# A change to a kernel

A Trainium2 kernel in raw Bass. Each change is traced through the code before it is run; then its result is given, and at the end why.

## The kernel

This version passes the check below. Parts that the changes do not touch are left out, as marked.

~~~python
import math
from contextlib import ExitStack
import concourse.bass as bass
from concourse import mybir
from concourse.alu_op_type import AluOpType as ALU
F32 = mybir.dt.float32
U32 = mybir.dt.uint32
I32 = mybir.dt.int32
ACT = mybir.ActivationFunctionType
AX = mybir.AxisListType.X
P = 128
LN_EPS = 1e-5
TOP_K = 8
NOWHERE = 1 << 15
GONE = -3.0e38
BANKS = 8
RING = 4
RESULTS = 8
ORDER_A = [
    (0, "pre", "ctxT", "dve"), (1, "post", "va1", "dve"), (2, "pre", "k0", "act"), (2, "post", "wo", "dve"),
    (4, "pre", "k1", "act"), (4, "pre", "xT", "dve"), (5, "pre", "q", "dve"), (5, "post", "lnT", "act"),
    (6, "pre", "v2", "dve"), (6, "post", "h_in", "act"), (8, "post", "gate_f", "act"), (9, "own", "r0", "act"),
    (11, "post", "gate_g", "act"), (12, "own", "va0", "dve"), (13, "own", "r1", "act"), (15, "pre", "v01", "dve"),
    (15, "post", "gate_i", "act"),
]
ORDER_C = [
    (1, "post", "va1", "dve"), (2, "own", "v11", "act"), (2, "post", "wo", "dve"), (2, "own", "v12", "act"),
    (3, "pre", "k0", "dve"), (4, "own", "v10", "act"), (4, "pre", "k2", "dve"), (5, "post", "lnT", "act"),
    (5, "pre", "k4", "dve"), (6, "pre", "k1", "act"), (6, "pre", "k3", "dve"), (7, "own", "r0", "act"),
    (8, "post", "router", "dve"), (9, "pre", "k5", "act"), (9, "pre", "xT", "dve"), (10, "own", "va0", "dve"),
    (11, "post", "shared_up", "act"), (11, "pre", "k7", "dve"), (11, "pre", "q0", "act"), (12, "pre", "v00", "dve"),
    (12, "pre", "v01", "act"), (13, "pre", "v02", "act"), (13, "post", "rank", "dve"), (14, "pre", "q1", "act"),
    (14, "pre", "k6", "dve"), (15, "own", "r1", "act"), (15, "post", "shared_down", "dve"),
]
def wait(eng, sem, value):
    if isinstance(value, int) and value <= 0:
        return
    eng.wait_ge(sem, value)
def wait_apart(eng, sem, value, spare):
    wait(eng, sem, value)
    if not isinstance(value, int):
        eng.tensor_copy(spare[:, 0:1], spare[:, 1:2])
# ... lines 43 to 58 left out
class Lanes:
    def __init__(self, order, n_seq):
        self.order, self.n_seq = order, n_seq
        self.lane = {name: lane for _, _, name, lane in order}
        self.n = {(lane, k): sum(x[1] == k and x[3] == lane for x in order)
                  for lane in set(self.lane.values()) for k in ("pre", "post", "own")}
    def before(self, i, name):
        lane = self.lane[name]
        pre, post, own = (self.n[lane, k] for k in ("pre", "post", "own"))
        const = isinstance(i, int)
        if const and i < 0:
            base, has = 0, {"pre"}
        elif const and i == 0:
            base, has = pre, {"pre", "own"}
        elif const and i == self.n_seq:
            base, has = self.n_seq * (pre + own) + (i - 1) * post, {"post"}
# ... lines 75 to 78 left out
        for _, kind, x, of in self.order:
# ... lines 80 to 88 left out
    def run(self, hooks, i, h, par, first=False, last=False):
        for slot, kind, name, _ in self.order:
            if (h is not None and slot != h) or name not in hooks:
                continue
            if (kind == "post" and first) or (kind == "pre" and last):
                continue
            if h is None and kind != ("pre" if first else "post"):
                continue
            j = i + {"pre": 1, "post": -1, "own": 0}[kind]
            hooks[name](j, par if kind == "own" else 1 - par, self.before(i, name))
# ... lines 99 to 113 left out
    NB, NQ, _ = t["x"].shape
    E = t["L1_ffn_W_up"].shape[0]
    cap = -(-NB * NQ // P) * P + P
    tiles = (TOP_K * NB * NQ + (P - 1) * E) // P
    return cap, -(-tiles // 16) * 16
def allocate(nc, es, t):
    def sb(name, shape):
        return es.enter_context(nc.sbuf_tensor(name, shape, F32))
    NB, NQ, D = t["x"].shape
    H = 16
# ... lines 124 to 126 left out
    w = dict(
        ident=sb("ident", [P, P]),
# ... lines 129 to 138 left out
        earlier=sb("earlier", [P, P]),
# ... lines 140 to 147 left out
    NB, NQ, D = t["x"].shape
# ... lines 149 to 162 left out
        NB, NQ, D = t["x"].shape
# ... lines 164 to 168 left out
def load_sequence(sp, t, to, j, par, x_free=None, ctx_free=None):
    if x_free:
        x_free()
    sp.dma_start(to.xt[par][:], seq(t["x"], j)).then_inc(to.x_in[par], 16)
# ... lines 173 to 177 left out
    rows = ctx[bass.ds(j, 1)].rearrange("o k d -> (o k) d")
    sp.dma_start(to.ctxn[par][:, :full, :], rows[:full * P].rearrange("(c p) d -> p c d", p=P)).then_inc(to.ctx_in[par], 16)
    sp.dma_start(to.ctxn[par][:NK - full * P, full, :], rows[full * P:]).then_inc(to.ctx_in[par], 16)
def setup(nc, t, w, bank, first):
    NB, NQ, D = t["x"].shape
    H, CC = 16, D // P
    DK0 = D // H
    E = t["L1_ffn_W_up"].shape[0]
    with ExitStack() as es:
        def sb(name, shape):
            return es.enter_context(nc.sbuf_tensor(name, shape, F32))
        def sem(name):
            return es.enter_context(nc.semaphore(name))
# ... lines 191 to 193 left out
        more = sem("more_consts")
# ... lines 195 to 216 left out
        columns = [
            (w["bq0"], "L0_xattn_bq"), (w["bk0"], "L0_xattn_bk"), (w["gate_bias"][:, 0, :], "L0_ffn_bf"),
            (w["gate_bias"][:, 1, :], "L0_ffn_bi"), (w["gate_bias"][:, 2, :], "L0_ffn_bc"), (in_c, "L0_ffn_in_c"),
        ]
        n_loads = len(loads) + len(columns)
        EARLY = 6
        with nc.Block() as block:
# ... lines 224 to 235 left out
            def _(pool):
                ident = w["ident"]
                nc.gpsimd.memset(ident[:], 0.0).then_inc(consts, 1)
# ... lines 239 to 259 left out
            def _(pe):
# ... lines 261 to 267 left out
                ident = w["ident"]
# ... lines 269 to 327 left out
def layer0_phase(nc, t, w, bank, arriving, x1pre_d, ctxT_d, rows_d):
    x, ctx = t["x"], t["ctx_512"]
    NB, NQ, D = x.shape
    NK = ctx.shape[1]
    H, CC = 16, D // P
    DK = D // H
    KEYS = key_chunks(NK)
    KC = len(KEYS)
# ... lines 336 to 338 left out
    uses = Lanes(ORDER_A, NB)
    s_bank, pt_bank = bank[0:4], bank[4:6]
    lane_bank = {"dve": bank[6], "act": bank[7]}
    ident, g_tanh = w["ident"], w["g_tanh"]
    LEAD = 4
    RING = 8
    PT_RING = 16
# ... lines 346 to 362 left out
    for one, other in (("ctxT", "k0"), ("ctxT", "k1"), ("ctxT", "v01"), ("ctxT", "v2"), ("xT", "q"), ("va1", "wo"), ("wo", "lnT"),
                       ("lnT", "gate_f"), ("lnT", "gate_i"), ("lnT", "gate_g"), ("lnT", "h_in")):
        assert place(one) < place(other)
    last_post = later("gate_f", "gate_i", "gate_g", "h_in")
    with ExitStack() as es:
        def sb(name, shape):
            return es.enter_context(nc.sbuf_tensor(f"{name}_0", shape, F32))
        def sem(name):
            return es.enter_context(nc.semaphore(f"{name}_0"))
# ... lines 372 to 386 left out
        prob = sb("prob", [NQ, RING, KC * P])
        pT = sb("pT", [P, PT_RING, KC * NQ])
# ... lines 389 to 394 left out
        scored, maxed, exped = sem("scored"), sem("maxed"), sem("exped")
        turned, kept_dve, kept_act = sem("turned"), sem("kept_dve"), sem("kept_act")
# ... lines 397 to 401 left out
        def wait_kept(eng, i, n):
            by_dve, by_act = kept(i, n)
            wait(eng, kept_dve, by_dve)
            wait(eng, kept_act, by_act)
        def freed(eng, j, name):
            wait(eng, lane_free[uses.lane[name]], uses.out(j, name))
        with nc.Block() as block:
# ... lines 409 to 450 left out
            def _(pe):
                def scores(i, par, g):
                    wait(pe, exped, H * i + 4 * g)
# ... lines 454 to 458 left out
                    for r in range(4):
                        rows = slice(32 * r, 32 * r + 32)
                        pe.matmul(s_bank[r][:NQ, :NK], qT[par][rows, g // 2, g % 2, :], kT[par][rows, g // 2, :],
                                  start=True, stop=True).then_inc(scored, 1)
                def turn(i, n):
                    wait_kept(pe, i, n - 1)
                    pe.wait_ge(exped, H * i + n + 1)
                    for c in range(KC):
                        mm = pe.transpose(pt_bank[n % 2][:, c * NQ:(c + 1) * NQ],
                                          prob[:, n % RING, c * P:(c + 1) * P], ident[:NQ, :NQ])
                    mm.then_inc(turned, 1)
# ... lines 470 to 516 left out
                def v(name, cs):
                    def f(j, par, n):
                        misc = lane(name, n)
                        for a, c in enumerate(cs):
                            k, size = KEYS[c]
# ... lines 522 to 596 left out
            def full(eng, lane, n):
                eng.wait_ge(lane_full[lane], n + 1)
                return lane_bank[lane]
            def room_in_pT(eng, i, n):
                wait(eng, lane_full["dve"], uses.out(i - 1, f"va{n // 8}"))
            @block.scalar
            def _(act):
                def exponentials(i, par, n):
# ... lines 605 to 608 left out
                    wait(act, turned, H * i + n + 1 - RING)
                    nc.scalar.activation(prob[:, n % RING, :NK], s_bank[r][:NQ, :NK], ACT.Exp, bias=nmax[:, r:r + 1],
                                         accum_out=rsum[:, par, h:h + 1]).then_inc(exped, 1)
                def keep_turned(i, n):
                    act.wait_ge(turned, H * i + n + 1)
                    room_in_pT(act, i, n)
                    nc.scalar.copy(pT[:, n % PT_RING, :], pt_bank[n % 2][:, :KC * NQ]).then_inc(kept_act, 1)
                def keep_lnT(p, par, n):
                    misc = full(act, "act", n)
                    nc.scalar.copy(flat(x1T[:]), misc[:, :CC * NQ]).then_inc(lane_free["act"], 1)
# ... lines 619 to 624 left out
                def inverse(v):
                    def f(p, par, n):
                        misc = full(act, "act", n)
                        freed(act, p - 1, f"va{v}")
                        nc.scalar.copy(rT[:, v, :], misc[:, :NQ]).then_inc(lane_free["act"], 1)
# ... lines 630 to 639 left out
                def h_into(p, par, n):
                    misc = full(act, "act", n)
                    wait(act, stored, 16 * p)
                    nc.scalar.copy(stage[:, D:2 * D], misc[:NQ, :D]).then_inc(lane_free["act"], 1)
# ... lines 644 to 648 left out
                def next_exponentials(i, par, n, last):
                    if n + 4 < H:
                        exponentials(i, par, n + 4)
                    elif not last:
                        exponentials(i + 1, 1 - par, n + 4 - H)
# ... lines 654 to 671 left out
            def _(dve):
# ... lines 673 to 676 left out
                def keep_turned(i, n):
                    dve.wait_ge(turned, H * i + n + 1)
                    room_in_pT(dve, i, n)
                    nc.vector.tensor_copy(pT[:, n % PT_RING, :], pt_bank[n % 2][:, :KC * NQ]).then_inc(kept_dve, 1)
                def inverse(i, par, v):
                    heads = slice(H // NV * v, H // NV * (v + 1))
                    dve.wait_ge(exped, H * i + H // NV * (v + 1))
# ... lines 684 to 686 left out
                    nc.vector.tensor_copy(rexp[:, v, :].rearrange("q (h d) -> q h d", d=DK),
                                          rinv[:, heads].unsqueeze(2).to_broadcast([NQ, H // NV, DK])).then_inc(expanded, 1)
# ... lines 689 to 720 left out
                def keep_v(cs):
                    def f(j, par, n):
# ... lines 723 to 726 left out
                        for a, c in enumerate(cs):
                            size = KEYS[c][1]
# ... lines 729 to 819 left out
            def _(pool):
# ... lines 821 to 831 left out
                nc.gpsimd.memset(prob[:, :, NK:], 0.0).then_inc(padded, 1)
                nc.gpsimd.memset(nowhere[:], 0.0).then_inc(nowhere_made, 1)
                pool.wait_ge(nowhere_made, 1)
                nc.gpsimd.memset(nowhere[:, D:D + 1], float(NB * NQ * TOP_K)).then_inc(nowhere_made, 1)
# ... lines 836 to 851 left out
def layer1_phase(nc, t, w, bank, x1pre_d, ctxT_d, rows_d, x3_d, wdn, wup, table_d, table, beyond, all_landed, in_wq):
    x, ctx = t["x"], t["ctx_512"]
    NB, NQ, D = x.shape
    NK = ctx.shape[1]
    H, CC = 16, D // P
    DK = t["L1_xattn_Wq"].shape[1] // H
    PAIRS = H * DK // P
    KEYS = key_chunks(NK)
    KC = len(KEYS)
# ... lines 861 to 864 left out
    uses = Lanes(ORDER_C, NB)
    s_bank, pt_bank = bank[0:4], bank[4:6]
    lane_bank = {"dve": bank[6], "act": bank[7]}
    ident, g_tanh = w["ident"], w["g_tanh"]
    RING = 8
    PT_RING = 12
# ... lines 871 to 883 left out
    for one, other in ([("xT", "q0"), ("xT", "q1"), ("va1", "wo"), ("wo", "lnT"), ("lnT", "router"), ("lnT", "shared_up"),
                        ("router", "rank"), ("shared_up", "shared_down"), ("r0", "va0")]):
# ... lines 886 to 890 left out
    with ExitStack() as es:
        def sb(name, shape):
            return es.enter_context(nc.sbuf_tensor(f"{name}_1", shape, F32))
        def sem(name):
            return es.enter_context(nc.semaphore(f"{name}_1"))
# ... lines 896 to 900 left out
        h_in, xln, xT = in_wup([NQ, D]), in_wup([NQ, D]), in_wup([P, CC, NQ])
        kT, qT, ctxT = (kT0, kT1), (qT0, qT1), (ctxT0, ctxT1)
        prob = in_wup([NQ, RING, KC * P])
        vals = in_wup([P, KC, H * DK])
        rexp = in_wup([NQ, PER * DK])
        assert 2 * PAIRS * (NK + NQ) + 2 * NK + 2 * D + CC * NQ + RING * KC * P > E // 4 * 3 * D
# ... lines 907 to 911 left out
        pT = sb("pT", [P, PT_RING, KC * NQ])
# ... lines 913 to 918 left out
        placing, w8 = sb("placing", [NQ, 2 + TOP_K, E]), sb("w8", [NQ, 2 * TOP_K])
        slot_w = sb("slot_w", [NQ, TOP_K])
        ids = es.enter_context(nc.sbuf_tensor("ids", [NQ, TOP_K], U32))
        numbers = es.enter_context(nc.sbuf_tensor("numbers", [NQ, TOP_K], I32))
        rows = sb("rows", [NQ, TOP_K, D + 2])
        rows_last = flat(pT[:])[:NQ, :TOP_K * (D + 2)].rearrange("q (k d) -> q k d", k=TOP_K)
        ids_last, slot_w_last = in_wq([NQ, TOP_K]).bitcast(U32), in_wq([NQ, TOP_K])
# ... lines 926 to 928 left out
        tiles_i, tiles = in_wq([P, 2, E]).bitcast(I32), in_wq([P, E])
        upto, picked, ahead, more = (in_wq([P, E]) for _ in range(4))
# ... lines 931 to 933 left out
        overlaps = flat(pT[:])[:, TOP_K * (D + 2):TOP_K * (D + 2) + CH * P]
# ... lines 935 to 938 left out
        scored, maxed, exped = sem("scored"), sem("maxed"), sem("exped")
        turned, kept_dve, kept_act = sem("turned"), sem("kept_dve"), sem("kept_act")
        inverted, expanded = sem("inverted"), sem("expanded")
        lane_full, lane_free = ({lane: sem(f"{lane}_lane_{a}") for lane in lane_bank} for a in ("full", "free"))
        x_stats, x_rstd, x_normed, xres_ready = sem("x_stats"), sem("x_rstd"), sem("x_normed"), sem("xres_ready")
        y_stats, y_rstd, y_normed = sem("y_stats"), sem("y_rstd"), sem("y_normed")
        spare_set, prob_padded = sem("spare_set"), sem("prob_padded")
        h_in_ready, h_ready, x2_ready = sem("h_in_ready"), sem("h_ready"), sem("x2_ready")
        routed, sig_exp, kept_rows = sem("routed"), sem("sig_exp"), sem("kept_rows")
        placed, scattered, shared, shared_exp = sem("placed"), sem("scattered"), sem("shared"), sem("shared_exp")
        wdn_in, numbered, renumbered, weighted = sem("wdn_in"), sem("numbered"), sem("renumbered"), sem("weighted")
        def wait_kept(eng, i, n):
            by_dve, by_act = kept(i, n)
            wait(eng, kept_dve, by_dve)
            wait(eng, kept_act, by_act)
        def freed(eng, j, name):
            wait(eng, lane_free[uses.lane[name]], uses.out(j, name))
        def all_freed(eng, j, *names):
            for of in lane_bank:
                mine = [name for name in names if uses.lane[name] == of]
                if mine:
                    freed(eng, j, later(*mine))
        with nc.Block(no_gpsimd_drain=True) as block:
            @block.sync
            def _(sp):
                def load(j, par):
# ... lines 965 to 967 left out
                    all_freed(sp, j - 2, *(f"k{p}" for p in range(PAIRS)), *(f"v0{c}" for c in range(KC)))
                    all_freed(sp, j - 2, *(f"v1{c}" for c in range(KC)))
# ... lines 970 to 994 left out
                sp.wait_ge(turned, H * NB)
# ... lines 996 to 1008 left out
            def _(pe):
                def scores(i, par, g):
                    wait(pe, exped, H * i + 4 * g)
                    all_freed(pe, i, f"q{g // 2}", f"k{2 * g}", f"k{2 * g + 1}")
                    for r in range(4):
                        rows_of = slice(DK * (r % 2), DK * (r % 2) + DK)
# ... lines 1015 to 1027 stand in the diff
                def other_lane(name, j, before):
                    if uses.lane[before] != uses.lane[name]:
                        freed(pe, j, before)
                def left(mm, name):
                    mm.then_inc(lane_full[uses.lane[name]], 1)
                def values(g):
                    def f(i, par, n):
                        out = lane(f"va{g}", n)
                        all_freed(pe, i, *(f"v{g}{c}" for c in range(KC)))
                        wait_kept(pe, i, PER * (g + 1))
                        for a in range(PER // 2):
                            for c, (_, size) in enumerate(KEYS):
                                for b in range(2):
                                    m = PER * g + 2 * a + b
                                    mm = pe.matmul(out[DK * b:DK * b + DK, a * NQ:(a + 1) * NQ], vals[:size, c, DK * m:DK * m + DK],
                                                   pT[:size, (H * i + m) % PT_RING, c * NQ:(c + 1) * NQ], start=(c == 0), stop=(c == KC - 1))
                        left(mm, f"va{g}")
                    return f
                def transposed(name, src, ready):
                    def f(j, par, n):
                        misc = lane(name, n)
                        pe.wait_ge(ready, j + 1)
                        for c in range(CC):
                            mm = pe.transpose(misc[:, c * NQ:(c + 1) * NQ], src[:, c * P:(c + 1) * P], ident[:NQ, :NQ])
# ... lines 1052 to 1071 left out
                def v(half, c):
                    def f(j, par, n):
                        misc = lane(f"v{half}{c}", n)
                        pe.wait_ge(ctx_in[par], loads(j, par))
                        k, size = KEYS[c]
                        mm = pe.matmul(misc[:size, :HALF], ctxT[par][:, k:k + size],
# ... lines 1078 to 1080 left out
                def inverse(g):
                    def f(p, par, n):
                        misc = lane(f"r{g}", n)
                        pe.wait_ge(expanded, NG * p + g + 1)
                        for a in range(PER // 2):
                            mm = pe.transpose(misc[:, a * NQ:(a + 1) * NQ], rexp[:, a * P:(a + 1) * P], ident[:NQ, :NQ])
# ... lines 1087 to 1099 left out
                def rank(p, par, n):
                    misc = lane("rank", n)
                    pe.wait_ge(routed, N_ROUTER * p + 5)
                    wait(pe, placed, N_PLACED * p)
# ... lines 1104 to 1112 left out
                def shared_down(p, par, n):
                    misc = lane("shared_down", n)
                    pe.wait_ge(shared, 3 * (p + 1))
# ... lines 1116 to 1120 left out
                hooks |= {f"v{half}{c}": v(half, c) for half in range(2) for c in range(KC)} | {f"r{g}": inverse(g) for g in range(NG)}
                hooks |= {f"va{g}": values(g) for g in range(NG)}
                for _ in range(20):
                    pe.transpose(bank[0][:, :P], ident[:], ident[:])
                uses.run(hooks, -1, None, 1, first=True)
                pe.wait_ge(prob_padded, 1)
                scores(0, 0, 0)
                def next_scores(i, par, g, last):
                    if g + 1 < NT:
                        scores(i, par, g + 1)
                    elif not last:
                        scores(i + 1, 1 - par, 0)
                def body(i, par, first, last):
# ... lines 1134 to 1149 stand in the diff
                    pe.matmul(bank[0][:, :E], w["ones"][:NQ, :], rt[:, 4, :], start=False, stop=True).then_inc(counted, 1)
                rank_alone = hooks["rank"]
                def rank_and_count(p, par, n):
                    rank_alone(p, par, n)
                    count()
                hooks["rank"] = rank_and_count
                uses.run(hooks, NB, None, 0, last=True)
                for c in range(CH):
                    pe.wait_ge(made, N_MADE - CH + c + 1)
                    mm = pe.matmul(bank[1][:, c * P:(c + 1) * P], w["ones"][:], overlaps[:, c * P:(c + 1) * P], start=True, stop=True)
                mm.then_inc(spread, 1)
                pe.wait_ge(weighted, NB)
                for _ in range(24):
                    pe.transpose(bank[0][:, :P], ident[:], ident[:])
            def full(eng, lane, n):
                eng.wait_ge(lane_full[lane], n + 1)
                return lane_bank[lane]
            def valued(eng, i, g):
                wait(eng, lane_full["dve"], uses.out(i, f"va{g}"))
            def room_in_pT(eng, i, n):
                last = H * i + n - PT_RING
                valued(eng, last // H, last % H // PER)
            def room_in_vals(eng, j, half):
                valued(eng, j - 1, half)
            @block.scalar
            def _(act):
                def exponentials(i, par, n):
                    r = n % 4
                    act.wait_ge(maxed, H * i + n + 1)
                    if n == 0:
                        wait(act, inverted, NG * (i - 1))
# ... lines 1181 to 1190 stand in the diff
                        wait(act, scored, H * (j - 1))
                        nc.scalar.activation(flat(qT[par][:, 4 * g:4 * g + 4, :]), misc[:, :4 * NQ], ACT.Copy,
                                             scale=float(DK) ** -0.5).then_inc(lane_free["act"], 1)
                    return f
                def k(p):
                    def f(j, par, n):
                        misc = full(act, "act", n)
                        wait(act, scored, H * (j - 1))
                        nc.scalar.copy(kT[par][:, p, :], misc[:, :NK]).then_inc(lane_free["act"], 1)
                    return f
                def v(half, c):
                    def f(j, par, n):
                        misc = full(act, "act", n)
                        room_in_vals(act, j, half)
                        nc.scalar.copy(vals[:KEYS[c][1], c, half * HALF:(half + 1) * HALF], misc[:KEYS[c][1], :HALF]).then_inc(lane_free["act"], 1)
                    return f
                def inverse(g):
                    def f(p, par, n):
                        misc = full(act, "act", n)
                        freed(act, p if g else p - 1, f"va{1 - g}")
                        nc.scalar.copy(rT[:], misc[:, :PER // 2 * NQ]).then_inc(lane_free["act"], 1)
                    return f
                def keep_lnT(p, par, n):
                    misc = full(act, "act", n)
                    nc.scalar.copy(flat(x1T[:]), misc[:, :CC * NQ]).then_inc(lane_free["act"], 1)
                def tanh_h(j):
                    act.wait_ge(h_in_ready, j + 1)
                    wait(act, x2_ready, j)
                    nc.scalar.activation(h_in[:], h_in[:], ACT.Tanh).then_inc(h_ready, 1)
# ... lines 1220 to 1222 left out
                def shared_exps(p, par, n):
                    misc = full(act, "act", n)
                    wait(act, shared, 3 * p)
                    nc.scalar.copy(z[:], misc[:, :NQ]).then_inc(lane_free["act"], 1)
                    act.wait_ge(lane_free["act"], n + 1)
                    nc.scalar.activation(sig[:, 0, :], z[:], ACT.Exp, scale=-1.0).then_inc(shared_exp, 1)
                hooks = {f"q{g}": q(g) for g in range(2)} | {f"k{p}": k(p) for p in range(PAIRS) if uses.lane[f"k{p}"] == "act"}
                hooks |= {f"v{half}{c}": v(half, c) for half in range(2) for c in range(KC) if uses.lane[f"v{half}{c}"] == "act"} | {f"r{g}": inverse(g) for g in range(NG)}
                hooks |= {"router": lambda p, par, n: sigmoid_exp(p), "shared_up": shared_exps, "lnT": keep_lnT}
                tanh_h(0)
                uses.run(hooks, -1, None, 1, first=True)
                for n in range(4):
                    exponentials(0, 0, n)
                def next_exponentials(i, par, n, last):
                    if n + 4 < H:
                        exponentials(i, par, n + 4)
                    elif not last:
                        exponentials(i + 1, 1 - par, n + 4 - H)
                def tanhs(i, n, last):
                    if n == 0 and not last:
                        tanh_h(i + 1)
                def body(i, par, first, last):
                    for g in range(NT):
# ... lines 1246 to 1267 stand in the diff
                nc.scalar.copy(rows_last[:, :, 0:D], x1ln[:].unsqueeze(1).to_broadcast([NQ, TOP_K, D])).then_inc(kept_rows, 1)
                uses.run(hooks, NB, None, 0, last=True)
            @block.vector
            def _(dve):
                def maximum(i, n):
# ... lines 1273 to 1282 stand in the diff
                    nc.vector.reciprocal(rinv[:, heads], rsum[:, par, heads]).then_inc(inverted, 1)
                    dve.wait_ge(inverted, NG * i + g + 1)
                    freed(dve, i if g else i - 1, f"r{1 - g}")
                    nc.vector.tensor_copy(rexp.rearrange("q (h d) -> q h d", d=DK),
                                          rinv[:, heads].unsqueeze(2).to_broadcast([NQ, PER, DK])).then_inc(expanded, 1)
# ... lines 1288 to 1303 left out
                def h_sum(j, par):
                    dve.wait_ge(x_in[par], loads(j, par))
                    wait(dve, h_ready, j)
                    nc.vector.tensor_tensor(h_in[:], xt[par][:, D:2 * D], w["cf"][:NQ, :], ALU.add).then_inc(h_in_ready, 1)
                def moments_x(j, par):
                    src = xt[par][:, 0:D]
                    dve.wait_ge(h_ready, j + 1)
                    nc.vector.scalar_tensor_tensor(out=src, in0=h_in[:], scalar=g_tanh[:NQ, 2:3], in1=src,
# ... lines 1312 to 1360 left out
                def choose(p):
                    step = counter(routed, N_ROUTER, p, 2)
                    step(nc.vector.max(rts[:, 0:TOP_K], rt[:, 2, :]))
                    step(nc.vector.match_replace(rt[:, 3, :], rts[:, 0:TOP_K], rt[:, 2, :], GONE))
# ... lines 1365 to 1377 left out
                def place_in(p, par, n):
# ... lines 1379 to 1381 left out
                    step = counter(placed, N_PLACED, p, 0)
                    step(nc.vector.tensor_tensor(placing[:, 1, :], placing[:, 0, :], rt[:, 4, :], ALU.mult))
                    step(nc.vector.max(w8[:, 0:TOP_K], placing[:, 1, :]), False)
                def pick(p, ks):
                    for k in ks:
                        nc.vector.scalar_tensor_tensor(out=placing[:, 2 + k, :], in0=placing[:, 1, :], scalar=w8[:, k:k + 1], in1=rt[:, 6, :],
                                                       op0=ALU.is_equal, op1=ALU.mult,
                                                       accum_out=w8[:, TOP_K + k:TOP_K + k + 1]).then_inc(placed, 1)
                def place_end(p):
                    nc.vector.tensor_tensor(w["chosen"][:], w["chosen"][:], rt[:, 4, :], ALU.add).then_inc(placed, 1)
                    if p < NB - 1:
                        wait(dve, scattered, 16 * TOP_K * p)
                    nc.vector.tensor_scalar(ids[:] if p < NB - 1 else ids_last, w8[:, 0:TOP_K], -1.0, None, ALU.add).then_inc(placed, 1)
                    dve.wait_ge(placed, N_PLACED * p + N_PLACED - 1)
                    nc.vector.tensor_scalar(slot_w[:] if p < NB - 1 else slot_w_last, w8[:, TOP_K:], g_tanh[:NQ, 3:4], None, ALU.mult).then_inc(placed, 1)
                def shared_silu(p):
                    dve.wait_ge(shared_exp, p + 1)
                    freed(dve, p - 1, "shared_down")
                    nc.vector.tensor_scalar(sig[:, 1, :], sig[:, 0, :], 1.0, None, ALU.add).then_inc(shared, 1)
                    dve.wait_ge(shared, 3 * p + 1)
                    nc.vector.reciprocal(hs[:], sig[:, 1, :]).then_inc(shared, 1)
                    dve.wait_ge(shared, 3 * p + 2)
                    nc.vector.tensor_tensor(hs[:], hs[:], z[:], ALU.mult).then_inc(shared, 1)
# ... lines 1405 to 1412 left out
                hooks |= {f"v{half}{c}": keep_v(half, c) for half in range(2) for c in range(KC) if uses.lane[f"v{half}{c}"] == "dve"}
# ... lines 1414 to 1417 left out
                def parts(i, n, par, first, last):
                    for at, part in parts_y:
                        if n == at and not first:
                            part(i - 1)
                    for at, part in parts_x:
                        if n == at and not last:
                            part(i + 1, 1 - par)
                nc.vector.memset(prob[:, :, NK:], 0.0).then_inc(prob_padded, 1)
# ... lines 1426 to 1429 left out
                uses.run(hooks, -1, None, 1, first=True)
                for n in range(4):
                    maximum(0, n)
                def next_maximum(i, par, n, last):
                    if n + 4 < H:
                        maximum(i, n + 4)
                    elif not last:
                        maximum(i + 1, n + 4 - H)
                def inverses(i, par, n):
                    for v, at in enumerate((6, 11)):
                        if n == at:
                            inverse(i, par, v)
                def body(i, par, first, last):
                    for g in range(NT):
                        n = 4 * g
                        inverses(i, par, n)
                        uses.run(hooks, i, n, par, first, last)
# ... lines 1447 to 1463 left out
                def post(name):
# ... lines 1465 to 1477 left out
                def tile_table():
# ... lines 1479 to 1483 left out
                    for c in range(CH):
                        for to, of in enumerate((w["ones"][:, :E], ahead, more)):
                            step(nc.vector.scalar_tensor_tensor(out=picked, in0=upto, scalar=tau[:, c:c + 1], in1=of,
                                                                op0=ALU.is_le, op1=ALU.mult, accum_out=found[:, to, c:c + 1]))
# ... lines 1488 to 1493 left out
                def overlapped():
                    step(nc.vector.tensor_scalar(all_landed, upto[0:1, E - 1:E], float(RESULTS), None, ALU.add))
                    step(nc.vector.tensor_tensor(found[:, 3, :], found[:, 3, :], found[:, 2, :], ALU.subtract))
                    for c in range(CH):
                        step(nc.vector.tensor_scalar(overlaps[:, c * P:(c + 1) * P], ident[:], found[:, 3, c:c + 1], None, ALU.mult))
# ... lines 1499 to 1502 left out
                post("va1")
                post("wo")
                moments_y(p)
                norm_y(p)
                post("router")
# ... lines 1508 to 1510 left out
                post("rank")
                pick(p, range(TOP_K))
# ... lines 1513 to 1517 left out
                post("shared_down")
                overlapped()
            @block.gpsimd
            def _(pool):
                def power(st, j, counted, rstd):
                    pool.wait_ge(counted, 3 * j + 3)
                    nc.gpsimd.tensor_tensor(st[:, 9:10], st[:, 8:9], w["neg_half"][:NQ, :], ALU.pow).then_inc(rstd, 1)
                def residual_x(j, par):
                    pool.wait_ge(x2_ready, j + 1)
                    freed(pool, j - 2, "wo")
                    nc.gpsimd.tensor_tensor(xres[par][:], xt[par][:, 0:D], w["tgbo"][1][:NQ, :], ALU.add).then_inc(xres_ready, 1)
                def fill(p):
                    pool.wait_ge(y_normed, p + 1)
                    wait(pool, scattered, 16 * TOP_K * p)
                    for k in range(TOP_K):
                        mv = nc.gpsimd.tensor_copy(rows[:, k, 0:D], x1ln[:])
                    mv.then_inc(kept_rows, 1)
                    if not (isinstance(p, int) and p == 0):
                        nc.gpsimd.tensor_scalar(rows[:, :, D], rows[:, :, D], float(NQ * TOP_K), None, ALU.add).then_inc(renumbered, 1)
                def weighted_rows(p):
                    if not (isinstance(p, int) and p == 0):
                        pool.wait_ge(renumbered, p)
                    pool.wait_ge(kept_rows, p + 1)
                    pool.wait_ge(placed, N_PLACED * (p + 1))
                    nc.gpsimd.tensor_copy(rows[:, :, D + 1], slot_w[:]).then_inc(weighted, 1)
                    pool.wait_ge(weighted, p + 1)
                def spaced(p, k):
                    pool.wait_ge(exped, H * (p + 2) + 4 + 4 * k // 4)
                def scatter(p, ks, apart=True):
                    for k in ks:
                        if apart:
                            spaced(p, k)
                        nc.gpsimd.indirect_dma_start(rows_d, bass.IndirectOffsetOnAxis(ap=ids[:, k:k + 1], axis=0),
                                                     rows[:, k, :], None).then_inc(scattered, 16)
                def before(j, par):
                    power(stats[:, 0, :], j, x_stats, x_rstd)
                    residual_x(j, par)
                def after(p):
                    power(stats[:, 1, :], p, y_stats, y_rstd)
                    if not (isinstance(p, int) and p == 0):
                        weighted_rows(p - 1)
                        scatter(p - 1, range(TOP_K))
                    fill(p)
                nc.gpsimd.iota(numbers[:], pattern=[[1, TOP_K]], base=0, channel_multiplier=TOP_K).then_inc(numbered, 1)
                pool.wait_ge(numbered, 1)
                nc.gpsimd.tensor_copy(rows[:, :, D], numbers[:]).then_inc(numbered, 1)
# ... lines 1564 to 1575 left out
                scatter(p - 1, range(TOP_K // 2), apart=False)
                power(stats[:, 1, :], p, y_stats, y_rstd)
                scatter(p - 1, range(TOP_K // 2, TOP_K), apart=False)
                pool.wait_ge(kept_rows, p + 1)
                nc.gpsimd.tensor_scalar(rows_last[:, :, D], rows[:, :, D], float(NQ * TOP_K), None, ALU.add).then_inc(renumbered, 1)
                pool.wait_ge(renumbered, p)
                pool.wait_ge(placed, N_PLACED * (p + 1))
                nc.gpsimd.tensor_copy(rows_last[:, :, D + 1], slot_w_last).then_inc(weighted, 1)
                pool.wait_ge(weighted, p + 1)
                for k in range(TOP_K):
                    nc.gpsimd.indirect_dma_start(rows_d, bass.IndirectOffsetOnAxis(ap=ids_last[:, k:k + 1], axis=0),
                                                 rows_last[:, k, :], None).then_inc(scattered, 16)
                pool.wait_ge(scattered, 16 * TOP_K * NB)
def expert_phase(nc, t, w, bank, rows_d, results_d, x3_d, out, table, beyond, all_landed, wup, wdn):
    NB, NQ, D = t["x"].shape
    E = t["L1_ffn_W_up"].shape[0]
    CAP, N = experts_shape(t)
    RB = 8
    TURN = 16
    RES = RESULTS
# ... lines 1596 to 1598 left out
    with ExitStack() as es:
        def sem(name):
            return es.enter_context(nc.semaphore(name))
# ... lines 1602 to 1612 left out
        res = [of([P, D]) for of in (in_wk, in_wv) for _ in range(RES // 2)]
# ... lines 1614 to 1619 left out
        ident = w["ident"]
        OWN = NB * NQ // P
        RUN, GAP = 4 * D, 8
        GROUP = RUN // D
        assert OWN * P == NB * NQ and OWN % GROUP == 0 and TOP_K * D == 2 * RUN
        in_wup, in_wdn = pieces(wup), pieces(wdn)
        EACH = E * D // (2 * (RUN + GAP))
        got = [of([P, 2, RUN + GAP]) for of in (in_wup, in_wdn) for _ in range(EACH)]
        GOT = len(got)
# ... lines 1629 to 1633 left out
        nothing = sb("nothing", [P, RES])
# ... lines 1635 to 1660 left out
        def rows_of(n, b):
# ... lines 1662 to 1667 left out
        with nc.Block() as block:
# ... lines 1669 to 1704 left out
            def _(pe):
# ... lines 1706 to 1753 left out
                for n in range(OWN):
                    if not on_pe(n):
                        continue
                    one, to = got[n % GOT], bank[pe_sums(n) % 2][:, :D]
# ... lines 1758 to 1765 left out
            def _(dve):
# ... lines 1767 to 1777 left out
                for n in range(OWN):
# ... lines 1779 to 1787 left out
                    to = x3[:, n // GROUP, n % GROUP * D:(n % GROUP + 1) * D]
                    dve.wait_ge(summed, mine + 3)
                    nc.vector.tensor_tensor(to, to, one[:, 0, :D], ALU.add).then_inc(added, 1)
            @block.scalar
            def _(act):
                def stage_weights(n, b):
                    wait(act, upped, n + 1 - STAGE)
                    e = from_table(mybir.EngineType.Activation, n, 0, E - 1)
                    nc.scalar.copy(staged_w[b % STAGE], wup[:, bass.ds(e, 1), :].rearrange("p o d -> p (o d)")).then_inc(w_staged, 1)
# ... lines 1797 to 1799 left out
                def keep_result(n, b):
                    wait(act, res_out[b % RES], passes(n, b, RES))
                    act.wait_ge(downed, n + 1)
                    nc.scalar.activation(res[b % RES], bank[4 + b % DOWN][:, :D], ACT.Copy, scale=rows_of(n, b)[:, D + 1:D + 2]).then_inc(res_made, 1)
# ... lines 1804 to 1834 left out
def build_kernel(nc, t, out):
    NB, NQ, D = t["x"].shape
# ... lines 1837 to 1844 left out
    with ExitStack() as es:
        def sb(name, shape, dt=F32):
            return es.enter_context(nc.sbuf_tensor(name, shape, dt))
        bank = [es.enter_context(nc.psum_tensor(f"bank{n}", [P, 512], F32)) for n in range(BANKS)]
# ... lines 1849 to 1883 left out
~~~

## The check

Each version is built for the chip and then run in the instruction-level simulator with its race detector on. The run must end, and the outputs must be finite and agree with the reference within bounds. A version can fail by a data race, a semaphore race, a deadlock, NaN or inf, wrong values, a read of memory that it has not written, or a refusal by the build. The simulator fills memory that was never written with NaN and refuses most reads of bytes that still belong to an earlier tile.

## Change 1, to the kernel above

~~~diff
--- before.py
+++ after.py
@@ -1015,13 +1015,20 @@
                         p = 2 * g + r // 2
                         pe.matmul(s_bank[r][:NQ, :NK], qT[par][rows_of, p, :], kT[par][rows_of, p, :],
                                   start=True, stop=True).then_inc(scored, 1)
-                def turn(i, n):
-                    wait_kept(pe, i, n - 1)
-                    pe.wait_ge(exped, H * i + n + 1)
-                    for c in range(KC):
-                        mm = pe.transpose(pt_bank[n % 2][:, c * NQ:(c + 1) * NQ],
-                                          prob[:, n % RING, c * P:(c + 1) * P], ident[:NQ, :NQ])
-                    mm.then_inc(turned, 1)
+                def half_turned(n, c, low):
+                    rows_of = slice(0, DK) if low else slice(DK, NQ)
+                    size = rows_of.stop - rows_of.start
+                    at = (n % 2 * KC + c) * size
+                    return pe.transpose(pt_bank[0 if low else 1][:, at:at + size], prob[rows_of, n % RING, c * P:(c + 1) * P],
+                                        ident[rows_of, rows_of])
+                def turn_two(i, n):
+                    wait_kept(pe, i, n)
+                    pe.wait_ge(exped, H * i + n + 2)
+                    for m in (n, n + 1):
+                        for c in range(KC):
+                            half_turned(m, c, False)
+                            mm = half_turned(m, c, True)
+                    mm.then_inc(turned, 2)
                 def lane(name, n):
                     wait(pe, lane_free[uses.lane[name]], n)
                     return lane_bank[uses.lane[name]]
@@ -1134,16 +1141,18 @@
                     for g in range(NT):
                         n = 4 * g
                         uses.run(hooks, i, n, par, first, last)
+                        if g:
+                            turn_two(i, n - 2)
+                        elif not first:
+                            turn_two(i - 1, H - 2)
                         next_scores(i, par, g, last)
+                        turn_two(i, n)
                         uses.run(hooks, i, n + 1, par, first, last)
-                        turn(i, n)
-                        turn(i, n + 1)
                         uses.run(hooks, i, n + 2, par, first, last)
-                        turn(i, n + 2)
-                        turn(i, n + 3)
                         uses.run(hooks, i, n + 3, par, first, last)
                 for i in range(NB):
                     body(i, i % 2, i == 0, i == NB - 1)
+                turn_two(NB - 1, H - 2)
                 def count():
                     pe.wait_ge(exped, H * NB)
                     pe.matmul(bank[0][:, :E], w["ones"][:NQ, :], w["chosen"][:], start=True, stop=False)
@@ -1181,10 +1190,14 @@
                     wait(act, turned, H * i + n + 1 - RING)
                     nc.scalar.activation(prob[:, n % RING, :NK], s_bank[r][:NQ, :NK], ACT.Exp, bias=nmax[:, r:r + 1],
                                          accum_out=rsum[:, par, n:n + 1]).then_inc(exped, 1)
-                def keep_turned(i, n):
-                    act.wait_ge(turned, H * i + n + 1)
+                def keep_two(i, n):
+                    act.wait_ge(turned, H * i + n + 2)
                     room_in_pT(act, i, n)
-                    nc.scalar.copy(pT[:, (H * i + n) % PT_RING, :], pt_bank[n % 2][:, :KC * NQ]).then_inc(kept_act, 1)
+                    r = (H * i + n) % PT_RING
+                    to = pT[:, r:r + 2, :].rearrange("p h (c q) -> p (h c) q", c=KC)
+                    for rows_of, of in ((slice(0, DK), pt_bank[0]), (slice(DK, NQ), pt_bank[1])):
+                        size = rows_of.stop - rows_of.start
+                        nc.scalar.copy(to[:, :, rows_of], of[:, :2 * KC * size].rearrange("p (a q) -> p a q", q=size)).then_inc(kept_act, 1)
                 def q(g):
                     def f(j, par, n):
                         misc = full(act, "act", n)
@@ -1246,22 +1259,21 @@
                         n = 4 * g
                         tanhs(i, n, last)
                         uses.run(hooks, i, n, par, first, last)
+                        if g:
+                            keep_two(i, n - 2)
+                        elif not first:
+                            keep_two(i - 1, H - 2)
                         next_exponentials(i, par, n, last)
-                        tanhs(i, n + 1, last)
+                        keep_two(i, n)
+                        next_exponentials(i, par, n + 1, last)
                         uses.run(hooks, i, n + 1, par, first, last)
-                        keep_turned(i, n)
-                        keep_turned(i, n + 1)
-                        next_exponentials(i, par, n + 1, last)
-                        tanhs(i, n + 2, last)
+                        next_exponentials(i, par, n + 2, last)
                         uses.run(hooks, i, n + 2, par, first, last)
-                        next_exponentials(i, par, n + 2, last)
                         next_exponentials(i, par, n + 3, last)
-                        tanhs(i, n + 3, last)
                         uses.run(hooks, i, n + 3, par, first, last)
-                        keep_turned(i, n + 2)
-                        keep_turned(i, n + 3)
                 for i in range(NB):
                     body(i, i % 2, i == 0, i == NB - 1)
+                keep_two(NB - 1, H - 2)
                 act.wait_ge(y_normed, NB)
                 wait_kept(act, NB - 1, H)
                 act.wait_ge(lane_full["dve"], uses.out(NB - 1, "va1"))
@@ -1273,10 +1285,6 @@
                     r = n % 4
                     dve.wait_ge(scored, H * i + n + 1)
                     nc.vector.tensor_reduce(nmax[:, r:r + 1], s_bank[r][:NQ, :NK], AX, ALU.max, negate=True).then_inc(maxed, 1)
-                def keep_turned(i, n):
-                    dve.wait_ge(turned, H * i + n + 1)
-                    room_in_pT(dve, i, n)
-                    nc.vector.tensor_copy(pT[:, (H * i + n) % PT_RING, :], pt_bank[n % 2][:, :KC * NQ]).then_inc(kept_dve, 1)
                 def inverse(i, par, g):
                     heads = slice(PER * g, PER * (g + 1))
                     dve.wait_ge(exped, H * i + PER * (g + 1))
~~~

### Trace

1. The hunks, in order.
 - PE hunk 1: `turn` becomes `half_turned` and `turn_two`. It touches `pt_bank[0]` and `pt_bank[1]` (banks 4 and 5), `prob`, `ident`, and `turned` by +2 per pair.
 - PE hunk 2: new order of turns and scores in the body, plus a trailing `turn_two(NB - 1, H - 2)`.
 - ACT hunk 1: `keep_turned` becomes `keep_two`, with two copies into `pT[:, r:r+2, :]`, each `kept_act` +1.
 - ACT hunk 2: new order of keeps and exponentials, the no-op `tanhs` calls removed, and a trailing `keep_two`.
 - DVE hunk: its `keep_turned` is deleted.

2. Shapes. Eight pairs `k0`..`k7` with 16 heads give DK = 64. `v00`, `v01`, `v02` give KC = 3. Layer 0's `kT[par][rows, g // 2, :]` with two `k` hooks points to D = 256. NQ is not printed. `slice(DK, NQ)` needs NQ above 64, since otherwise the high half is empty. Nothing printed fixes NQ; with 64 < NQ <= 128 the high size is 1..64. That remains a small doubt.

3. Does each half fit its bank? `at = (n % 2 * KC + c) * size` reaches (1*3+2)*64 + 64 = 384 fp32 columns for the low half, under 512. The high half is no larger. Each transpose stays in one bank.

4. Are the operands legal? The low transpose reads `prob[0:64, ...]` with `ident[0:64, 0:64]`. The high one reads both from partition 64, with `ident[64:NQ, 64:NQ]` a true identity block. Input and identity begin at the same partition, a row-tile start, as in `scores`. Output is 128 partitions by `size`, fp32, from partition 0.

5. The two row tiles may run concurrently. The Trainium skill, in its PSUM page, warns that two row tiles writing one bank collide. Here `pt_bank[0 if low else 1]` gives each row tile its own bank for the whole phase, so consecutive low and high transposes never share one. Scores go to banks 0 to 3 and the hooks to banks 6 and 7.

6. Does `mm.then_inc(turned, 2)` cover all twelve transposes? It sits on the last low one. The tensor engine page of the Trainium skill says matmuls complete in program order even across tiles, so the last high transpose is done by then. The step of 2 is unlike every visible compute increment, and the overview lists compute semaphores as incrementing by 1. Whether a builder check refuses 2 is not shown. Numerically the totals are unchanged: 16 per sequence, and `sp.wait_ge(turned, H * NB)` is still met.

7. Copy layout. With n = 2 and i = 0, r = 2 and `to` is [P, 6, NQ], index h*3+c. The source index is (m % 2)*3 + c; m = 2 gives h = 0 and m = 3 gives h = 1. The columns `rows_of` are 0:64 from bank 4 and 64:NQ from bank 5. Merging (h c) is uniform: h steps 3*NQ and c steps NQ. For i = 1, n = 8: r = 24 % 12 = 0. r is always even and at most 10, so `r:r + 2` never passes 12. Every source column was written by one of the twelve transposes, on all 128 partitions. `values` reads `(H * i + m) % PT_RING`, the same place.

8. Is the PSUM pair safe from overwriting? Each pair reuses the same columns. `turn_two(i, n)` does `wait_kept(pe, i, n)`; the body of `kept` is left out, but its callers use it as "heads before n". The old ACT body kept all four heads of a group, so the count is H*i+n on `kept_act`. For i = 0, n = 2 that is 2: both copies of pair 0 done. The old form waited for n-1 because banks alternated; the new one waits for the whole previous pair. PE cannot write while ACT still reads.

9. Room in `pT`. `room_in_pT(act, i, n)` tests only head n, while head n+1 is written too. last = 16i + n - 12 is even, and last and last+1 fall in the same group of PER = 8. At i = 1, n = 0: last = 4, group `va0`. At n = 4: last = 8, `va1` of sequence 0. At n = 12: last = 16, `va0` of sequence 1. One wait covers both heads.

10. `prob` ring. Exponential m waits `turned` >= 16i + m - 7. At g = 1 (n = 4), PE has turned pair 0 in g = 0 and issues pair 2, then scores of group 2, then pair 4. ACT does keep 2, exp 8 (turned >= 1), keep 4, exp 9 (>= 2), exp 10 (>= 3), exp 11 (>= 4). Pair 2 brings `turned` to 4, so all are reachable. Into i+1: exp (i+1, 3) needs 16i+12, supplied by `turn_two(i, 10)` at g = 3. Reads are finished before each overwrite.

11. Could PE and ACT wait on each other? First trip: ACT issues exp 0..3; PE runs slot 0, then scores 1 (exped >= 4), then pair 0 (exped >= 2). ACT exp 4 follows scores 1, and keep 0 follows pair 0. Middle: PE pair n waits for keep n-2, which ACT issues before exp n+4; scores need exped through n+3, issued in the previous group. Last: `turn_two(NB-1, 14)` needs keep 12, issued by ACT in g = 3, followed by ACT's trailing keep.

12. Values. `va0` at slot 10 needs 8 heads kept: pair 6 is turned at g = 2 before slot 9, and ACT keeps it there. `va1` at slot 1 of the next body needs 16 kept: both engines handle pair 14 after slot 0. `keep_two(i, 0)` before `va1(i-1)` needs only `va0(i-1)`. `keep_two(i, 4)` comes after slot 1, and `keep_two(i, 12)` comes after slot 10. No circle.

13. Exp n+5 now precedes ACT's slot n+1, and exp n+6 precedes slot n+2. Can DVE's maximum depend on those hooks? DVE's body is left out. Suppose its hooks come first: at slot 2 PE issues `v11` (ACT lane), then `wo`, then `v12`. `wo` goes out without ACT freeing `v11`, so DVE can pass. At slot 5 `lnT` precedes `k4`, and at slot 13 `v02` needs only `v01` from slot 12, which ACT has done. At slot 14 `q1` precedes `k6`, and its lane's previous use is `v02` at slot 13, before exp (i+1, 2). At slot 6 `k1` needs only `lnT`, slot 5. None closes a cycle.

14. Removed code. `tanhs` acts only when n == 0, and that call remains. DVE's `keep_turned` has no visible caller; ACT kept all four heads of each group, so a DVE caller would have counted twice. The final reuse of `pT` still stands behind `wait_kept(act, NB - 1, H)` and the `va1` wait, both after the trailing keep.

15. Weighing. No printed line gives a race or a deadlock. The residual risks are the +2 increment, the unseen NQ and the hidden DVE body. The riskiest new access is PE rewriting both transpose banks for the next pair, closed by `wait_kept(pe, i, n)`. The forecast is a pass.

Verdict before the run: it passes the check (chance of passing: 80 in 100).

### Result

The version passed the check.

## Why change 1 passed

A near version failed with a data race:

~~~text
PsumBankConflict: PSUM bank conflict (core 0): PE WRITE(bank4) and the earlier PE WRITE(bank4) both use PSUM bank 4, partitions 0-31, and nothing orders them: the earlier instruction is PE instruction #5279 and engine PE is only synchronized with PE instructions through #5269. PSUM collision: two Tensor Engine matmuls from different row tiles (stationary operands at SBUF partitions 0 and 64, tiling mode 64x128) write the same PSUM bank quadrant (partitions 0-127 and 0-127) without ordering. The PE array runs different row tiles of one tiling mode concurrently; on trn2 this is NRT error 1004 (PSUM_COLLISION) at 4 or more fp32 columns per matmul and silently wrong sums at 1-2 columns.
[cut]
~~~

From that version to this one (the hunks that bear on the fault; 10 others are left out):

~~~diff
--- before.py
+++ after.py
@@ -1018,16 +1017,16 @@
                                   start=True, stop=True).then_inc(scored, 1)
                 def half_turned(n, c, low):
-                    some = slice(0, DK) if low else slice(DK, NQ)
-                    return pe.transpose(pt_bank[n % 2][:, c * NQ + some.start:c * NQ + some.stop],
-                                        prob[some, n % RING, c * P:(c + 1) * P], ident[some, some])
+                    rows_of = slice(0, DK) if low else slice(DK, NQ)
+                    size = rows_of.stop - rows_of.start
+                    at = (n % 2 * KC + c) * size
+                    return pe.transpose(pt_bank[0 if low else 1][:, at:at + size], prob[rows_of, n % RING, c * P:(c + 1) * P],
+                                        ident[rows_of, rows_of])
                 def turn_two(i, n):
                     wait_kept(pe, i, n)
                     pe.wait_ge(exped, H * i + n + 2)
-                    for c in range(KC):
-                        half_turned(n + 1, c, False)
-                        half_turned(n, c, True)
-                    for c in range(KC):
-                        half_turned(n, c, False)
-                        mm = half_turned(n + 1, c, True)
+                    for m in (n, n + 1):
+                        for c in range(KC):
+                            half_turned(m, c, False)
+                            mm = half_turned(m, c, True)
                     mm.then_inc(turned, 2)
                 def lane(name, n):
@@ -1195,8 +1191,12 @@
                     nc.scalar.activation(prob[:, n % RING, :NK], s_bank[r][:NQ, :NK], ACT.Exp, bias=nmax[:, r:r + 1],
                                          accum_out=rsum[:, par, n:n + 1]).then_inc(exped, 1)
-                def keep_turned(i, n):
-                    act.wait_ge(turned, H * i + n + 1)
+                def keep_two(i, n):
+                    act.wait_ge(turned, H * i + n + 2)
                     room_in_pT(act, i, n)
-                    nc.scalar.copy(pT[:, (H * i + n) % PT_RING, :], pt_bank[n % 2][:, :KC * NQ]).then_inc(kept_act, 1)
+                    r = (H * i + n) % PT_RING
+                    to = pT[:, r:r + 2, :].rearrange("p h (c q) -> p (h c) q", c=KC)
+                    for rows_of, of in ((slice(0, DK), pt_bank[0]), (slice(DK, NQ), pt_bank[1])):
+                        size = rows_of.stop - rows_of.start
+                        nc.scalar.copy(to[:, :, rows_of], of[:, :2 * KC * size].rearrange("p (a q) -> p a q", q=size)).then_inc(kept_act, 1)
                 def q(g):
                     def f(j, par, n):
~~~

The fragile place is the row tiling. `half_turned` splits each transpose into stationary operands at SBUF partitions 0 and 64, two row tiles that the PE array may run at once. The PSUM page of the Trainium skill and the message state the same rule: two row tiles of one tiling mode must not write one bank quadrant unordered. The line that keeps it is `pt_bank[0 if low else 1]`: low halves only ever write bank 4, high halves bank 5.

The near version used `pt_bank[n % 2]`, giving each head its own bank. Its first loop wrote `half_turned(n, c, True)` to bank 4 from partition 0. Its second wrote `half_turned(n, c, False)` to the same bank from partition 64, with no wait between. The message names bank 4, operands at 0 and 64, and PE synchronised only through #5269 when #5279 was the earlier write. The likely pair is the last low write of the first loop and the first high write of the second. Disjoint columns did not help, since the conflict is per bank and quadrant.

As in the near version, a pair writes both banks, and `wait_kept(pe, i, n)` holds the next pair until both copies are done. `keep_two` rejoins the halves through `to[:, :, rows_of]`, which fits the passing values.

On a chip. No chip run of this version is shown, and a pass in the simulator leaves that open.

The trace in hindsight. The forecast was right. Step 5 decided it, naming the row-tile collision and the line that avoids it; step 8 closed reuse of the banks. The pass settles step 6's doubt for this check: an increment of 2 is accepted. The near message's operand at partition 64 answers step 2: NQ exceeds 64. Step 8 rested on the left-out body of `kept`, step 13 on a supposed order in DVE's left-out body, and step 14 on the absence of a visible DVE caller.

To carry over. When a transpose is split over row tiles, list for each PSUM bank which row tiles write it between waits: choose the bank by row tile, not by head, since disjoint columns of a bank do not separate them.
